# A change to a kernel

A Trainium2 kernel in raw Bass. Each change is traced through the code before it is run; then its result is given, and at the end why.

## The inputs

From the reference program:

~~~python
kernel_name = 'mk_seq_postln_d1_jaxref_r4_b9ac87'
~~~

The reference program's inputs, by name, type and shape:

~~~text
L0_attn_x: float32 [4, 1024, 256]
L0_attn_Wq: float32 [256, 256]
L0_attn_Wk: float32 [256, 256]
L0_attn_Wv: float32 [256, 512]
L0_attn_Wg: float32 [256, 512]
L0_attn_gk_w1: float32 [256, 16]
L0_attn_gk_w2: float32 [16, 256]
L0_attn_gk_b: float32 [256]
L0_attn_Wo: float32 [512, 256]
L0_attn_rms_w: float32 [128]
L0_ffn_w1_w: float32 [1024, 256]
L0_ffn_w1_s: float32 [1024]
L0_ffn_w2_w: float32 [1024, 256]
L0_ffn_w2_s: float32 [1024]
L0_ffn_h1_w: float32 [1024, 1024]
L0_ffn_h1_s: float32 [1024]
L0_ffn_h2_w: float32 [1024, 1024]
L0_ffn_h2_s: float32 [1024]
L0_ffn_w3_w: float32 [256, 1024]
L0_ffn_w3_s: float32 [256]
~~~

## The kernel

This version passes the check below. Parts that the changes do not touch are left out, as marked.

~~~python
import numpy as np
import concourse.bass as bass
from concourse import mybir
from contextlib import ExitStack
F32 = mybir.dt.float32
F32R = mybir.dt.float32r
I32 = mybir.dt.int32
ALU = mybir.AluOpType
ACT = mybir.ActivationFunctionType
AX = mybir.AxisListType.X
P = 128
B, T, D = 4, 1024, 256
H, HK, HV = 4, 64, 128
LR = 16
DV = H * HV
C = 128
NT = T // C
TOK = B * C
KC = D // P
HP = H // 2
G = HP * B
LEVELS = 7
HID = 1024
MC = HID // P
EPS = 1e-5
GATE_NORM = 16.0
NQ = HP * 8
NL = HP * 7
NG = 15
N123 = 2 * KC * HID + MC * D
NH = MC * HID
LOOKS = 4
NCHECK = NT * LOOKS
CW = (N123 + 2 * NH) // NCHECK
def level_masks():
    m = np.zeros((P, LEVELS, 64), np.float32)
    for l in range(LEVELS):
        s = 1 << l
        for col in range(64):
            block = col // s
            m[2 * s * block:2 * s * block + s, l, col] = 1.0
    return m
def build(nc, x, xT, w_attn, w_o, gk1, gk2, gk_b, rms_w, w123, wh1, wh2, s_in, w3_s, consts, level_mask, out):
    ctx = ExitStack()
    with ctx:
        def sem(name):
            return ctx.enter_context(nc.semaphore(name))
        def sb_in(scope):
            return lambda name, shape, dt=F32: scope.enter_context(nc.sbuf_tensor(name, shape, dt))
        sb = sb_in(ctx)
        ps = ctx.enter_context(nc.psum_tensor("ps", [P, 8, 512], F32))
# ... lines 52 to 57 left out
        def x1_tile(t):
            return x1[:, bass.ds(t * (B * D), B * D)]
        def x1_row(t, b):
            return x1[:, bass.ds(t * (B * D) + b * D, D)]
# ... lines 62 to 85 left out
        xs = a_("xs", [P, KC, TOK])
# ... lines 87 to 95 left out
        q2 = a_("q2", [P, G, 2, C])
# ... lines 97 to 123 left out
        tot_at = {l: sum(G * (C >> m) for m in range(1, l)) for l in range(1, LEVELS + 1)}
        def total(l):
            n = C >> l
            if l == 0:
                return decay[:, :, :]
            flat = tot[:, :, :].rearrange("p g c -> p (g c)")
            return flat[:, tot_at[l]:tot_at[l] + G * n].rearrange("p (g n) -> p g n", g=G)
# ... lines 131 to 147 left out
        dw = nc.dram_tensor("dw", [P, N123 + 2 * NH], F32, kind="Internal").ap()
# ... lines 149 to 160 left out
        flag_done = sem("flag_done")
        zeroed = sem("zeroed")
        gk1_split = sem("gk1_split")
        w_split = sem("w_split")
        x_in = sem("x_in")
        xtok_in = sem("xtok_in")
        x_split = sem("x_split")
        g_done = sem("g_done")
        g_out = sem("g_out")
        ln_g = sem("ln_g")
        neg_g = sem("neg_g")
        act_chain = sem("act_chain")
        w_hi = sem("w_hi")
        decay_ready = sem("decay_ready")
        q_ready = sem("q_ready")
        k_ready = sem("k_ready")
        tot_ready = sem("tot_ready")
        qk_ready = sem("qk_ready")
        lev_done = sem("lev_done")
        lev_out = sem("lev_out")
        diag_done = sem("diag_done")
        diag_out = sem("diag_out")
        kt_done = sem("kt_done")
        kt_out = sem("kt_out")
# ... lines 185 to 227 left out
        block = ctx.enter_context(nc.Block())
        passed = {nc.vector.engine: sem("passed_dve"), nc.gpsimd.engine: sem("passed_pool")}
        def wait_alone(eng, semaphore, value):
            eng.wait_ge(semaphore, value)
            eng.sem_inc(passed[eng.engine], 1)
        def g_vg(t, j):
            return t * NG + (7 + j)
        def g_next(t, j):
            return t * NG + (15 + j)
        @block.sync
        def _(sp):
            sp.dma_start(xs[:], xT[0]).then_inc(x_in, 16)
            sp.dma_start(raw_gk1, gk1).then_inc(gates_in, 16)
            sp.dma_start(gk2_sb[:], gk2).then_inc(gates_in, 16)
            sp.dma_start(gkb_sb[:], gk_b).then_inc(gates_in, 16)
            sp.dma_start(raw_attn[:, :, 0:2 * D], w_attn[:, :, 0:2 * D]).then_inc(wqk_in, 16)
            sp.dma_start(raw_attn[:, :, 2 * D:], w_attn[:, :, 2 * D:]).then_inc(wrest_in, 16)
            sp.dma_start(raw_o, w_o).then_inc(wrest_in, 16)
            sp.dma_start(cst[:], consts).then_inc(consts_in, 16)
            sp.dma_start(masks[:], level_mask).then_inc(consts_in, 16)
            sp.dma_start(rms[:], rms_w.partition_broadcast(P)).then_inc(consts_in, 16)
            sp.dma_start(w3s[:], w3_s.partition_broadcast(P)).then_inc(consts_in, 16)
            sp.dma_start(scales[:], s_in).then_inc(consts_in, 16)
            sp.dma_start(dw[:, 0:N123], w123).then_inc(w123_copied, 16)
            sp.wait_ge(w123_copied, 16)
            def stage_piece(t, i, free=True):
                if free:
                    sp.wait_ge(checked, t * LOOKS + i - 1)
                sp.dma_start(stage[:, i % 2, :], dw[:, bass.ds(t * LOOKS * CW + i * CW, CW)]).then_inc(stage_in[i % 2], 16)
            def tile_loads(t, more_x=True, first=False):
                stage_piece(t, 0, free=not first)
                stage_piece(t, 1, free=not first)
                if more_x:
                    sp.wait_ge(x_split, t + 1)
                    sp.dma_start(xs[:], xT[bass.ds(t + 1, 1)].rearrange("o p c n -> (o p) c n")).then_inc(x_in, 16)
                else:
                    stage_piece(t, 2)
                    stage_piece(t, 3)
                if not first:
                    sp.wait_ge(y_out, t * B)
                sp.dma_start(xtok[:], x[:, bass.ds(t * C, C), :].rearrange("b p d -> p b d")).then_inc(xtok_in, 16)
                if more_x:
                    stage_piece(t, 2)
                    stage_piece(t, 3)
            tile_loads(0, first=True)
            sp.dma_start(w123r[:].bitcast(F32), dw[:, 0:N123]).then_inc(w123_in, 16)
            sp.dma_start(dw[:, N123:N123 + NH], wh1).then_inc(wh_copied, 16)
            sp.dma_start(dw[:, N123 + NH:], wh2).then_inc(wh_copied, 16)
            tile_loads(1)
            sp.wait_ge(wh_copied, 32)
            with sp.Fori(2, NT - 1) as t:
                tile_loads(t)
            tile_loads(NT - 1, more_x=False)
            sp.wait_ge(g_done, g_vg(NT - 1, 8))
            sp.wait_ge(lev_out, NT * NL)
            sp.dma_start(wh1r[:].bitcast(F32), dw[:, N123:N123 + NH].rearrange("p (c n) -> p c n", c=MC)).then_inc(wh1_in, 16)
            sp.wait_ge(o_done, NT * B)
            sp.dma_start(wh2r[:].bitcast(F32), dw[:, N123 + NH:].rearrange("p (c n) -> p c n", c=MC)).then_inc(wh2_in, 16)
            with sp.Fori(0, NT) as t:
                sp.wait_ge(y2_ready, t + 1)
                sp.dma_start(out[:, bass.ds(t * C, C), :].rearrange("b p d -> p b d"),
                             x1_tile(t).rearrange("p (b d) -> p b d", b=B)).then_inc(stored, 16)
            sp.wait_ge(stored, 16 * NT)
        @block.tensor
        def _(pe):
            def split_product(dst, pairs):
                n = 3 * len(pairs)
                i = 0
                for w_hi, w_lo, x_h, x_l in pairs:
                    for a, b in ((w_hi, x_h), (w_hi, x_l), (w_lo, x_h)):
                        last = nc.tensor.matmul(dst, a, b, start=i == 0, stop=i == n - 1)
                        i += 1
                return last
            def feature_group(n, j, t_is_first=False):
                if not (t_is_first and j < 3):
                    pe.wait_ge(g_out, n - 2)
                bank = bank_g[j % 3]
# ... lines 305 to 307 left out
                elif j < 3:
                    pe.wait_ge(g_out, n - j + 1)
                    m = j - 1
                    last = nc.tensor.matmul(ps[:, bank, :], gk2_sb[:, m * P:(m + 1) * P], r_sb,
                                            start=True, stop=True)
                else:
                    off = (j - 3) * P
                    last = split_product(ps[:, bank, :], [
# ... lines 316 to 318 left out
            def token_group(t, j):
                pe.wait_ge(g_out, g_vg(t, j) - 2)
                b = j % B
                off = 2 * D if j < B else 4 * D
                last = split_product(ps[:, bank_g[(7 + j) % 3], :], [
                    (x_hi[:, c, b * C:(b + 1) * C], x_lo[:, c, b * C:(b + 1) * C],
                     wa_hi[:, c, off:off + DV], wa_lo[:, c, off:off + DV]) for c in range(KC)])
                last.then_inc(g_done, 1)
            def level(t, l, first=False):
                s = 1 << l
                for hp in range(HP):
                    pe.wait_ge(q_ready, t * NQ + HP * l + hp + 1)
                    if l == 0:
                        pe.wait_ge(g_out, t * NG + 7)
                        if not first:
                            pe.wait_ge(st_out, t * B - 1 + hp)
                    else:
                        pe.wait_ge(k_ready, t * NL + HP * (l - 1) + hp + 1)
                        pe.wait_ge(lev_out, t * NL + HP * (l - 1) + hp + 1)
                    for b in range(B):
                        g = hp * B + b
                        right = q2[:, g, :, :].rearrange("p h (n s) -> p h n s", s=2 * s)[:, :, :, s:2 * s]
                        last = nc.tensor.matmul(ps[:, bank_s[hp], b * C:(b + 1) * C], k[:, g, :], right,
                                                start=True, stop=True)
                    last.then_inc(lev_done, 1)
            def diag(t):
                pe.wait_ge(qk_ready, t + 1)
                for g in range(G):
                    last = nc.tensor.matmul(ps[:, bank_x, 2 * g:2 * g + 2], qk[:, g, :], select,
                                            start=True, stop=True)
                last.then_inc(diag_done, 1)
            def transpose_o(t, b):
                if b == 0:
                    pe.wait_ge(diag_out, t + 2)
                else:
                    pe.wait_ge(ogt_lo_out, t * B + b)
                pe.wait_ge(og_ready, t * B + b + 1)
                for h in range(H):
                    last = nc.tensor.transpose(ps[:, bank_x, h * P:(h + 1) * P],
                                               og[:, b, h * P:(h + 1) * P], ident)
                last.then_inc(ogt_done, 1)
            def project_o(t, b):
                pe.wait_ge(ogt_lo_out, t * B + b + 1)
                if b >= 2:
                    pe.wait_ge(y_out, t * B + b - 1)
                split_product(ps[:, bank_o[b % 2], 0:D], [
                    (ogt_hi[:, h, :], ogt_lo[:, h, :], wo_hi[:, h, :], wo_lo[:, h, :])
                    for h in range(H)]).then_inc(wo_done, 1)
            def transpose_k(t):
                for hp in range(HP):
                    pe.wait_ge(lev_out, t * NL + NL - HP + hp + 1)
                    pe.wait_ge(k_ready, t * NL + NL - HP + hp + 1)
                    for b in range(B):
                        g = hp * B + b
                        last = nc.tensor.transpose(ps[:, bank_s[hp], b * P:(b + 1) * P], k[:, g, :], ident)
                    last.then_inc(kt_done, 1)
            def attend(t, b, first):
                if b == 0:
                    pe.wait_ge(q_ready, t * NQ + NQ)
                    pe.wait_ge(g_out, g_vg(t, 3) + 1)
                    pe.wait_ge(diag_out, t + 1)
                    if first:
                        pe.wait_ge(zeroed, 4)
                    else:
                        pe.wait_ge(y_out, t * B)
                        pe.wait_ge(st_out, t * B)
                if b >= 2:
                    pe.wait_ge(o_out, t * B + b - 1)
                for hp in range(HP):
                    g = hp * B + b
                    for par in range(2):
                        h = 2 * hp + par
                        dst = ps[:, bank_o[b % 2], h * HV:(h + 1) * HV]
                        nc.tensor.matmul(dst, q2[:, g, par, :], state[:, g, par, :], start=True, stop=False)
                        last = nc.tensor.matmul(dst, att[:, g, par, :], v[:, b, h * HV:(h + 1) * HV],
                                                start=False, stop=True)
                last.then_inc(o_done, 1)
            def new_state(t, b):
                pe.wait_ge(kt_out, t * HP + HP)
                if b >= 2:
                    pe.wait_ge(st_out, t * B + b - 1)
                for hp in range(HP):
                    g = hp * B + b
                    last = nc.tensor.matmul(ps[:, bank_s[b % 2], hp * 2 * HV:(hp + 1) * 2 * HV], kt[:, g, :],
                                            v[:, b, hp * 2 * HV:(hp + 1) * 2 * HV], start=True, stop=True)
                last.then_inc(st_done, 1)
            def transpose_x1(src):
                for c in range(KC):
                    for b in range(B):
                        last = nc.tensor.transpose(ps[:, 6 + c, b * C:(b + 1) * C], src(b, c), ident)
                    last.then_inc(tp_done, 1)
            def tile(t, first=False, last=False):
                if first:
                    pe.wait_ge(w_split, 2)
                    pe.wait_ge(consts_in, 5 * 16)
                token_group(t, 0)
                level(t, 0, first)
                diag(t)
                token_group(t, 1)
                level(t, 1)
                token_group(t, 2)
                if not first:
                    transpose_o(t - 1, 0)
                for b in range(3):
                    level(t, 2 + b)
                    if not first:
                        project_o(t - 1, b)
                        transpose_o(t - 1, b + 1)
                    if b < 2:
                        token_group(t, 3 + b)
                level(t, 5)
                if not first:
                    project_o(t - 1, 3)
                token_group(t, 5)
                level(t, 6)
                token_group(t, 6)
                token_group(t, 7)
                if last:
                    pe.wait_ge(lev_out, NT * NL)
                    transpose_x1(lambda b, c: x1[:, b * D + c * P:b * D + (c + 1) * P])
                    for b in range(B):
                        attend(t, b, first)
                    return
                transpose_k(t)
                nxt = lambda j: feature_group(g_next(t, j), j)
                attend(t, 0, first)
                pe.wait_ge(x_split, t + 2)
                nxt(0)
                new_state(t, 0)
                attend(t, 1, first)
                nxt(1)
                nxt(2)
                new_state(t, 1)
                attend(t, 2, first)
                nxt(3)
                new_state(t, 2)
                attend(t, 3, first)
                nxt(4)
                new_state(t, 3)
                nxt(5)
                nxt(6)
# ... lines 460 to 472 left out
            def ffn(exact):
                as_is = (lambda a: a) if exact else (lambda a: a.bitcast(F32))
                def product(dst, w, h_hi, h_lo, m, ready):
                    n = w.shape[1]
                    for c in range(n):
                        ready(c)
                        for half in (h_hi, h_lo):
                            last = nc.tensor.matmul(
                                dst, as_is(w[:, c, m * P:(m + 1) * P]), as_is(half[:, c, :]),
                                start=c == 0 and half is h_hi, stop=c == n - 1 and half is h_lo)
                    return last
                def last_heads(b):
                    pe.wait_ge(og_ready, (NT - 1) * B + b + 1)
                    if b == 0:
                        pe.wait_ge(o_out, NT * B)
                    else:
                        pe.wait_ge(ogt_lo_out, (NT - 1) * B + b)
                    for h in range(H):
                        last = nc.tensor.transpose(ps[:, bank_o[0], h * P:(h + 1) * P],
                                                   og[:, b, h * P:(h + 1) * P], ident)
                    last.then_inc(ogt_done, 1)
                def last_project(b):
                    pe.wait_ge(ogt_lo_out, (NT - 1) * B + b + 1)
                    if b:
                        pe.wait_ge(y_out, (NT - 1) * B + b)
                    split_product(ps[:, bank_o[1], 0:D], [
                        (ogt_hi[:, h, :], ogt_lo[:, h, :], wo_hi[:, h, :], wo_lo[:, h, :])
                        for h in range(H)]).then_inc(wo_done, 1)
                def ffn_tile(t, first=False, last=False):
                    for m in range(MC):
# ... lines 503 to 510 left out
                        def ready(c):
                            if m == 0:
                                pe.wait_ge(tp_lo, t * KC + c + 1)
                        bank = pair_1[m % 3]
                        product(ps[:, bank, :], w1r, x1t_hi, x1t_lo, m, ready)
                        product(ps[:, bank + 1, :], w2r, x1t_hi, x1t_lo, m,
                                lambda c: None).then_inc(f1_done, 1)
                        if first and 3 <= m < 7:
                            last_project(m - 3)
# ... lines 520 to 528 left out
                        def ready(c):
                            if m == 0:
                                pe.wait_ge(lo_ready, t * 3 * MC + c + 1)
# ... lines 532 to 536 left out
                        def ready(c):
                            if m == 0:
                                pe.wait_ge(lo_ready, t * 3 * MC + MC + c + 1)
# ... lines 540 to 570 left out
        def _(act):
            chain = [0]
            def evacuate(n, j, dst, func, **kw):
                act.wait_ge(g_done, n + 1)
                nc.scalar.activation(dst, ps[0:dst.shape[0], bank_g[j % 3], :], func, **kw).then_inc(g_out, 1)
            def half(hp):
                return slice(hp * B, (hp + 1) * B)
            def feature_out(n, j, t=None):
                if j == 0:
                    if t is not None:
                        act.wait_ge(x1_done, t)
                    evacuate(n, j, r_sb, ACT.Copy)
                elif j < 3:
                    evacuate(n, j, gl[:, half(j - 1), :].rearrange("p b c -> p (b c)"), ACT.Identity,
                             bias=gkb_sb[:, j - 1:j])
                elif j < 5:
                    evacuate(n, j, q[:, half(j - 3), :].rearrange("p b c -> p (b c)"), ACT.Copy,
                             scale=HK ** -0.5)
                else:
                    evacuate(n, j, k[:, half(j - 5), :].rearrange("p b c -> p (b c)"), ACT.Copy)
            def softplus(t, n, first=False):
                act.preload_act_table_set("natural_log_exp_and_others")
                act.wait_ge(g_out, n)
                if not first:
                    act.wait_ge(diag_done, t)
                nc.scalar.activation(ex[:], gl[:], ACT.Abs).then_inc(act_chain, 1)
                act.wait_ge(act_chain, t * 2 + 1)
                nc.scalar.activation(ex[:], ex[:], ACT.Exp, scale=-1.0).then_inc(act_chain, 1)
                act.wait_ge(act_chain, t * 2 + 2)
                nc.scalar.activation(ex[:], ex[:], ACT.Ln, bias=1.0).then_inc(ln_g, 1)
            def decays(t):
                act.wait_ge(neg_g, t + 1)
                nc.scalar.activation(decay[:], ex[:], ACT.Exp, scale=1.0 / GATE_NORM).then_inc(decay_ready, 1)
            def hi_o(t, b):
                act.wait_ge(ogt_done, t * B + b + 1)
                nc.scalar.activation(ogt_hi[:].rearrange("p h c -> p (h c)"), ps[:, bank_x, :],
                                     ACT.Copy).then_inc(ogt_hi_out, 1)
            def v_out(t, b):
                evacuate(g_vg(t, b), 7 + b, v[:, b, :], ACT.Copy)
            def gate_out(t, b):
                evacuate(g_vg(t, 4 + b), 11 + b, gate[:, b, :], ACT.Silu)
            def square(t, b):
                act.wait_ge(o_done, t * B + b + 1)
                if b:
                    act.wait_ge(o_out, t * B + b)
                nc.scalar.activation(sq[:], ps[:, bank_o[b % 2], :], ACT.Square).then_inc(sq_done, 1)
            def x1_hi(t):
                for c in range(KC):
                    act.wait_ge(tp_done, t * KC + c + 1)
                    nc.scalar.activation(x1t_hi[:, c, :], ps[:, 6 + c, :], ACT.Copy).then_inc(tp_hi, 1)
            def root_heads(t):
                act.wait_ge(rms_in, t + 1)
                nc.scalar.activation(sroot, smean, ACT.Sqrt).then_inc(rms_root, 1)
            def normed_heads(t):
                act.wait_ge(rrms_done, t + 1)
                for b in range(B):
                    for h in range(H):
                        o_h = og[:, b, h * HV:(h + 1) * HV]
                        op = nc.scalar.activation(o_h, o_h, ACT.Copy, scale=rrms[:, b * H + h:b * H + h + 1])
                    op.then_inc(og_ready, 1)
            def round_piece(t, i, first=False):
                act.wait_ge(stage_in[i % 2], t * (LOOKS // 2 * 16) + (i // 2 + 1) * 16)
                if not first:
                    act.wait_ge(checked, t * LOOKS + i)
                nc.scalar.activation(rounded[:], stage[:, i % 2, :], ACT.Copy).then_inc(rounded_done, 1)
            def tile(t, first=False, last=False):
                v_out(t, 0)
                if not first:
                    root_heads(t - 1)
                    normed_heads(t - 1)
                v_out(t, 1)
                if last:
                    round_piece(t, 0)
                v_out(t, 2)
                if not first:
                    hi_o(t - 1, 0)
                for b in range(1, 4):
                    if not first:
                        hi_o(t - 1, b)
                    if b < 3:
                        (v_out if b == 1 else gate_out)(t, 3 if b == 1 else 0)
                    if last:
                        round_piece(t, b)
                if not last:
                    round_piece(t, 0, first)
                for b in range(1, 4):
                    gate_out(t, b)
                if not first:
                    act.wait_ge(ln_in, t)
                    nc.scalar.activation(sdev, vare, ACT.Sqrt).then_inc(ln_root, 1)
                if last:
                    x1_hi(0)
                    for b in range(B):
                        square(t, b)
                    return
                for hp in range(HP):
                    act.wait_ge(kt_done, t * HP + hp + 1)
                    nc.scalar.activation(kt[:, half(hp), :].rearrange("p b c -> p (b c)"),
                                         ps[:, bank_s[hp], :], ACT.Copy).then_inc(kt_out, 1)
                nxt = lambda j: feature_out(g_next(t, j), j, None if first else t)
                square(t, 0)
                nxt(0)
                round_piece(t, 1)
                square(t, 1)
                round_piece(t, 2)
                nxt(1)
                nxt(2)
                softplus(t + 1, g_next(t, 3))
                round_piece(t, 3)
                square(t, 2)
                nxt(3)
                decays(t + 1)
                square(t, 3)
                nxt(4)
                nxt(5)
                nxt(6)
            act.wait_ge(gates_in, 3 * 16)
            for j in range(3):
                feature_out(j, j)
            softplus(0, 3, first=True)
            for j in range(3, 7):
                feature_out(j, j)
            decays(0)
            tile(0, first=True)
            with act.Fori(1, NT - 1) as t:
                tile(t)
            tile(NT - 1, last=True)
            def hi_part(t, m):
                act.wait_ge(ha_ready, t * MC + m + 1)
                nc.scalar.activation(ha_hi[:, m, :], hf[:, m % 2, :], ACT.Copy).then_inc(hi1_ready, 1)
            def gelu(t, layer, m):
                j = layer * MC + m
                act.wait_ge(f23_done, t * 2 * MC + (j - MC) + 1)
                act.wait_ge(lo_ready, t * 3 * MC + j - 1)
                nc.scalar.activation(hf[:, m % 2, :], ps[:, m % 4, :], ACT.Gelu,
                                     scale=scales[:, layer + 1, m:m + 1]).then_inc(gelu_done, 1)
            def last_heads_hi(b):
                act.wait_ge(ogt_done, (NT - 1) * B + b + 1)
                nc.scalar.activation(ogt_hi[:].rearrange("p h c -> p (h c)"), ps[:, bank_o[0], :],
                                     ACT.Copy).then_inc(ogt_hi_out, 1)
            def root_y2(n):
                act.wait_ge(ln2_in, n)
                nc.scalar.activation(sdev, vare, ACT.Sqrt).then_inc(ln2_root, 1)
            def ffn_tile(t, first=False, last=False):
                for m in range(MC):
                    if first and 3 <= m < 7:
                        last_heads_hi(m - 3)
                    act.wait_ge(f1_done, t * MC + m + 1)
                    if not (first and m < 2):
                        act.wait_ge(ha_ready, t * MC + m - 1)
                    nc.scalar.activation(sil[:, m % 2, :], ps[:, pair_1[m % 3], :], ACT.Silu,
# ... lines 722 to 725 left out
                if first:
                    act.wait_ge(ln_in, NT)
                    nc.scalar.activation(sdev, vare, ACT.Sqrt).then_inc(ln_root, 1)
                else:
                    root_y2(t)
                for m in range(MC):
# ... lines 732 to 743 left out
        def _(dve):
            def split_x(t):
                dve.wait_ge(x_in, t * 16 + 16)
                nc.vector.tensor_copy(x_hi[:], xs[:]).then_inc(xh_done, 1)
                dve.wait_ge(xh_done, t + 1)
                nc.vector.tensor_tensor(x_lo[:], xs[:], x_hi[:].bitcast(F32), ALU.subtract).then_inc(x_split, 1)
            def start_q(t, hp, n_q):
                dve.wait_ge(g_out, n_q)
                dve.wait_ge(decay_ready, t + 1)
                for par in range(2):
                    rows, gs = slice(par * HK, (par + 1) * HK), slice(hp * B, (hp + 1) * B)
                    op = nc.vector.tensor_tensor(q2[rows, gs, par, :], q[rows, gs, :], decay[rows, gs, :],
                                                 ALU.mult)
                op.then_inc(q_ready, 1)
            def level(t, l, first=False):
                s = 1 << l
                n = C // (2 * s)
                for hp in range(HP):
                    gs = slice(hp * B, (hp + 1) * B)
                    dve.wait_ge(lev_done, t * NL + HP * l + hp + 1)
                    dve.wait_ge(q_ready, t * NQ + HP * l + hp + 1)
                    if l or hp or not first:
                        dve.wait_ge(lev_out, t * NL + HP * l + hp)
                    if l == 1:
                        dve.wait_ge(diag_out, t + 1)
                    if l:
                        dve.wait_ge(tot_ready, t * LEVELS + l)
                    for par in range(2):
                        rows = slice(par * HK, (par + 1) * HK)
                        left = total(l)[rows, gs].rearrange("p g (n two) -> p g n two", two=2)[:, :, :, 0:1]
                        right = q2[rows, gs, par, :].rearrange("p g (n s) -> p g n s", s=2 * s)[:, :, :, s:2 * s]
                        op = nc.vector.tensor_tensor(right, right, left.to_broadcast([HK, B, n, s]), ALU.mult)
                    op.then_inc(q_ready, 1)
                    dst = att[:, gs, :, :].rearrange("p g h (n s) -> p (g h) n s", s=2 * s)[:, :, :, s:2 * s]
                    src = ps[:, bank_s[hp], :].rearrange("p (g n s) -> p g n s", n=n, s=s)
                    msk = masks[:, l, :].bitcast(I32).rearrange("p (o n s) -> p o n s", o=1, s=s)
                    nc.vector.copy_predicated(dst, msk.to_broadcast([P, 2 * B, n, s]), src).then_inc(lev_out, 1)
            def diagonal(t):
                dve.wait_ge(lev_out, t * NL + HP)
                wait_alone(dve, diag_done, t + 1)
                src = ps[:, bank_x, 0:2 * G].rearrange("p (g o) -> p g o", o=1)
                msk = ident.bitcast(I32).rearrange("p (o c) -> p o c", o=1)
                nc.vector.copy_predicated(att[:].rearrange("p g h c -> p (g h) c"),
                                          msk.to_broadcast([P, 2 * G, C]),
                                          src.to_broadcast([P, 2 * G, C])).then_inc(diag_out, 1)
            def inverse_roots(t):
                dve.wait_ge(rms_root, t + 1)
                nc.vector.reciprocal(rrms, sroot).then_inc(rrms_done, 1)
            def normed_heads(t):
                dve.wait_ge(rrms_done, t + 1)
                for b in range(B):
                    o_h = og[:, b, :].rearrange("p (h n) -> p h n", h=H)
                    sc = rrms[:, b * H:(b + 1) * H].rearrange("p (h o) -> p h o", o=1)
                    nc.vector.tensor_tensor(o_h, o_h, sc.to_broadcast([P, H, HV]), ALU.mult).then_inc(og_ready, 1)
            def lo_o(t, b):
                dve.wait_ge(ogt_hi_out, t * B + b + 1)
                nc.vector.tensor_tensor(ogt_lo[:].rearrange("p h c -> p (h c)"), ps[:, bank_x, :],
                                        ogt_hi[:].bitcast(F32).rearrange("p h c -> p (h c)"),
                                        ALU.subtract).then_inc(ogt_lo_out, 1)
            def residual(t, b, bank=None):
                if b == 0:
                    dve.wait_ge(xtok_in, t * 16 + 16)
                dve.wait_ge(wo_done, t * B + b + 1)
                bank = bank_o[b % 2] if bank is None else bank
                nc.vector.tensor_tensor(y[:, b, :], ps[:, bank, 0:D], xtok[:, b, :],
                                        ALU.add).then_inc(y_out, 1)
                dve.wait_ge(y_out, t * B + b + 1)
                nc.vector.bn_stats(stats[:, b, :], y[:, b, :]).then_inc(st_stats, 1)
                wait_alone(dve, st_stats, t * B + b + 1)
                nc.vector.bn_aggr(mv[:, b, :], stats[:, b, :]).then_inc(st_aggr, 1)
            def var_eps(n_aggr, done):
                dve.wait_ge(st_aggr, n_aggr)
                nc.vector.tensor_scalar(vare, mv[:, :, 1:2].rearrange("p b o -> p (b o)"), EPS, None,
                                        ALU.add).then_inc(done, 1)
            def norm_rows(src, dst, n_root, root, last_sem, n_rstd):
                dve.wait_ge(root, n_root)
                nc.vector.reciprocal(rstd, sdev).then_inc(rstd_done, 1)
                dve.wait_ge(rstd_done, n_rstd)
                for b in range(B):
                    op = nc.vector.tensor_scalar(dst(b), src(b), mv[:, b, 0:1], rstd[:, b:b + 1],
                                                 ALU.subtract, ALU.mult)
                op.then_inc(last_sem, 1)
            def finish_x1(t):
                norm_rows(lambda b: y[:, b, :], lambda b: x1_row(t, b), t + 1, ln_root, x1_done, t + 1)
            def neg_gate(t):
                dve.wait_ge(ln_g, t + 1)
                nc.vector.scalar_tensor_tensor(ex[:], gl[:], 0.0, ex[:], ALU.min, ALU.subtract).then_inc(neg_g, 1)
            def heads_out(t, b):
                dve.wait_ge(gw_ready, t * B + b + 1)
                dve.wait_ge(sq_done, t * B + b + 1)
                nc.vector.tensor_tensor(og[:, b, :], ps[:, bank_o[b % 2], :], gate[:, b, :], ALU.mult)
                nc.vector.tensor_reduce(ssum[:, b * H:(b + 1) * H], sq[:].rearrange("p (h n) -> p h n", h=H),
                                        AX, ALU.add).then_inc(o_out, 1)
            def state_out(t, b):
                dve.wait_ge(st_done, t * B + b + 1)
                if b == 0:
                    dve.wait_ge(tot_ready, t * LEVELS + LEVELS)
                for hp in range(HP):
                    g = hp * B + b
# ... lines 843 to 849 left out
            def head_means(t):
                dve.wait_ge(o_out, t * B + B)
                nc.vector.tensor_scalar(smean, ssum, 1.0 / HV, EPS, ALU.mult, ALU.add).then_inc(rms_in, 1)
            def x1_lo(t):
                for c in range(KC):
                    dve.wait_ge(tp_hi, t * KC + c + 1)
                    nc.vector.tensor_tensor(x1t_lo[:, c, :], ps[:, 6 + c, :], x1t_hi[:, c, :].bitcast(F32),
                                            ALU.subtract).then_inc(tp_lo, 1)
            def flag():
                dve.wait_ge(checked, NCHECK)
                nc.vector.tensor_reduce(flag_p, unequal, AX, ALU.max).then_inc(flag_local, 1)
                dve.wait_ge(flag_all, 1)
                nc.vector.tensor_scalar(flag_i[:], flag_f, 0.0, None, ALU.is_gt).then_inc(flag_done, 1)
            def look(t, i):
                dve.wait_ge(rounded_done, t * LOOKS + i + 1)
                nc.vector.scalar_tensor_tensor(rounded[:].bitcast(F32), stage[:, i % 2, :], 1.0,
                                               rounded[:].bitcast(F32), ALU.mult, ALU.not_equal,
                                               accum_out=unequal[:, bass.ds(t * LOOKS + i, 1)]).then_inc(checked, 1)
            def tile(t, first=False, last=False):
                if not first:
                    inverse_roots(t - 1)
                level(t, 0, first)
                diagonal(t)
                level(t, 1)
                if last:
                    look(t, 0)
                if not first:
                    lo_o(t - 1, 0)
                for b in range(3):
                    level(t, 2 + b)
                    if not first:
                        residual(t - 1, b)
                        lo_o(t - 1, b + 1)
                    if last:
                        look(t, b + 1)
                level(t, 5)
                if not last:
                    look(t, 0)
                if not first:
                    residual(t - 1, 3)
                    var_eps(t * B, ln_in)
                level(t, 6)
                if last:
                    flag()
                else:
                    dve.wait_ge(g_done, g_vg(t, 8))
                    split_x(t + 1)
                if not first:
                    finish_x1(t - 1)
                if last:
                    x1_lo(0)
                    for b in range(B):
                        heads_out(t, b)
                    head_means(t)
                    return
                heads_out(t, 0)
                state_out(t, 0)
                look(t, 1)
                heads_out(t, 1)
                state_out(t, 1)
                look(t, 2)
                neg_gate(t + 1)
                look(t, 3)
                heads_out(t, 2)
                state_out(t, 2)
                dve.wait_ge(o_done, t * B + B)
                start_q(t + 1, 0, g_next(t, 4))
                state_out(t, 3)
                start_q(t + 1, 1, g_next(t, 5))
                heads_out(t, 3)
                head_means(t)
            split_x(0)
            dve.wait_ge(gates_in, 3 * 16)
            dve.wait_ge(zeroed, 4)
            nc.vector.tensor_copy(gk1_hi[:, :, 0:LR], raw_gk1).then_inc(gk1_split, 1)
            dve.wait_ge(gk1_split, 1)
            nc.vector.tensor_tensor(gk1_lo[:, :, 0:LR], raw_gk1, gk1_hi[:, :, 0:LR].bitcast(F32),
                                    ALU.subtract).then_inc(gk1_split, 1)
            dve.wait_ge(wqk_in, 16)
            nc.vector.tensor_copy(wa_hi[:, :, 0:2 * D], raw_attn[:, :, 0:2 * D]).then_inc(w_hi, 1)
            dve.wait_ge(w_hi, 1)
            nc.vector.tensor_tensor(wa_lo[:, :, 0:2 * D], raw_attn[:, :, 0:2 * D],
                                    wa_hi[:, :, 0:2 * D].bitcast(F32), ALU.subtract).then_inc(w_split, 1)
            dve.wait_ge(wrest_in, 32)
            nc.vector.tensor_copy(wa_hi[:, :, 2 * D:], raw_attn[:, :, 2 * D:]).then_inc(w_hi, 1)
            nc.vector.tensor_copy(wo_hi[:], raw_o).then_inc(w_hi, 1)
            dve.wait_ge(w_hi, 3)
            nc.vector.tensor_tensor(wa_lo[:, :, 2 * D:], raw_attn[:, :, 2 * D:],
                                    wa_hi[:, :, 2 * D:].bitcast(F32), ALU.subtract)
            nc.vector.tensor_tensor(wo_lo[:], raw_o, wo_hi[:].bitcast(F32), ALU.subtract).then_inc(w_split, 1)
            neg_gate(0)
            start_q(0, 0, 4)
            start_q(0, 1, 5)
            dve.wait_ge(consts_in, 5 * 16)
            tile(0, first=True)
            with dve.Fori(1, NT - 1) as t:
                tile(t)
            tile(NT - 1, last=True)
            def lo_part(t, layer, m):
                dst = (ha_lo, hb_lo, ha_lo)[layer]
                hi = (ha_hi, hb_hi, ha_hi)[layer]
                if layer == 0:
                    dve.wait_ge(hi1_ready, t * MC + m + 1)
                else:
                    n = t * 2 * MC + (layer - 1) * MC + m + 1
                    dve.wait_ge(gelu_done, n)
                    nc.vector.tensor_copy(hi[:, m, :], hf[:, m % 2, :]).then_inc(hi23_ready, 1)
                    dve.wait_ge(hi23_ready, n)
                nc.vector.tensor_tensor(dst[:, m, :], hf[:, m % 2, :], hi[:, m, :].bitcast(F32),
                                        ALU.subtract).then_inc(lo_ready, 1)
            def last_heads_lo(b):
                dve.wait_ge(ogt_hi_out, (NT - 1) * B + b + 1)
                nc.vector.tensor_tensor(ogt_lo[:].rearrange("p h c -> p (h c)"), ps[:, bank_o[0], :],
                                        ogt_hi[:].bitcast(F32).rearrange("p h c -> p (h c)"),
                                        ALU.subtract).then_inc(ogt_lo_out, 1)
            def norm_y2(t):
                norm_rows(lambda b: xcur[:, b, :], lambda b: x1_row(t, b), t + 1, ln2_root, y2_ready, t + (NT + 1))
            def ffn_tile(t, first=False, last=False):
                if first:
                    inverse_roots(NT - 1)
                    normed_heads(NT - 1)
                for m in range(MC):
                    if first and m >= 4:
                        residual(NT - 1, m - 4, bank_o[1])
                    if first and 3 <= m < 7:
                        last_heads_lo(m - 3)
                    dve.wait_ge(sil_done, t * MC + m + 1)
                    if m >= 2 or not first:
                        dve.wait_ge(lo_ready, t * 3 * MC + m - 1)
                    nc.vector.scalar_tensor_tensor(hf[:, m % 2, :], ps[:, pair_1[m % 3] + 1, :],
                                                   scales[:, 1, m:m + 1], sil[:, m % 2, :], ALU.mult,
                                                   ALU.mult).then_inc(ha_ready, 1)
                    if m:
                        lo_part(t, 0, m - 1)
# ... lines 984 to 995 left out
                for b in range(B):
                    dve.wait_ge(f4_done, t * B + b + 1)
                    nc.vector.tensor_tensor(xcur[:, b, :], ps[:, 4 + b % 2, 0:D], w3s[:], ALU.mult).then_inc(f4_out, 1)
                    dve.wait_ge(f4_out, t * B + b + 1)
                    nc.vector.tensor_tensor(xcur[:, b, :], xcur[:, b, :], x1_row(t, b), ALU.add).then_inc(res2, 1)
# ... lines 1001 to 1009 left out
            norm_y2(NT - 1)
        @block.gpsimd
        def _(pool):
            nc.gpsimd.memset(gk1_hi[:].bitcast(F32), 0.0)
            nc.gpsimd.memset(gk1_lo[:].bitcast(F32), 0.0).then_inc(zeroed, 1)
            nc.gpsimd.memset(q2[:], 0.0).then_inc(zeroed, 1)
            nc.gpsimd.memset(att[:], 0.0).then_inc(zeroed, 1)
            nc.gpsimd.memset(state[:], 0.0).then_inc(zeroed, 1)
            pool.wait_ge(consts_in, 5 * 16)
            def totals(t, l):
                if l == 1:
                    pool.wait_ge(decay_ready, t + 1)
                else:
                    pool.wait_ge(tot_ready, t * LEVELS + (l - 1))
                pairs = total(l - 1).rearrange("p g (n two) -> p g n two", two=2)
                dst = total(l).rearrange("p g (n o) -> p g n o", o=1)
                nc.gpsimd.tensor_tensor(dst, pairs[:, :, :, 0:1], pairs[:, :, :, 1:2],
                                        ALU.mult).then_inc(tot_ready, 1)
            def level(t, l):
                s = 1 << l
                n = C // (2 * s)
                right = total(l).rearrange("p g (n two) -> p g n two", two=2)[:, :, :, 1:2]
                left = k[:].rearrange("p g (n s) -> p g n s", s=2 * s)[:, :, :, 0:s]
                for hp in range(HP):
                    gs = slice(hp * B, (hp + 1) * B)
                    pool.wait_ge(lev_done, t * NL + HP * l + hp + 1)
                    if l:
                        pool.wait_ge(k_ready, t * NL + HP * (l - 1) + hp + 1)
                        pool.wait_ge(tot_ready, t * LEVELS + l)
                    else:
                        pool.wait_ge(qk_ready, t + 1)
                    nc.gpsimd.tensor_tensor(left[:, gs], left[:, gs], right[:, gs].to_broadcast([P, B, n, s]),
                                            ALU.mult).then_inc(k_ready, 1)
            def tile(t, last=False):
                totals(t, 1)
                pool.wait_ge(g_out, t * NG + 7)
                pool.wait_ge(decay_ready, t + 1)
                nc.gpsimd.tensor_tensor(qk[:], q[:], k[:], ALU.mult).then_inc(qk_ready, 1)
                for l in range(LEVELS - last):
                    level(t, l)
                    if l + 2 <= LEVELS - last:
                        totals(t, l + 2)
                if last:
                    pool.wait_ge(flag_local, 1)
                    nc.gpsimd.partition_all_reduce(flag_f, flag_p, P, bass.bass_isa.ReduceOp.max).then_inc(flag_all, 1)
                for b in range(B):
                    pool.wait_ge(g_out, g_vg(t, 4 + b) + 1)
                    g_h = gate[:, b, :].rearrange("p (h n) -> p h n", h=H)
                    w_h = rms[:].rearrange("p (o n) -> p o n", o=1)
                    nc.gpsimd.tensor_tensor(g_h, g_h, w_h.to_broadcast([P, H, HV]), ALU.mult).then_inc(gw_ready, 1)
            with pool.Fori(0, NT - 1) as t:
                tile(t)
            tile(NT - 1, last=True)
            def copy_x1(t):
                nc.gpsimd.tensor_copy(xcur[:].rearrange("p b d -> p (b d)"), x1_tile(t)).then_inc(xcur_ready, 1)
            wait_alone(pool, x1_done, 2)
            copy_x1(1)
            with pool.Fori(2, NT) as t:
                wait_alone(pool, y2_ready, t - 1)
                copy_x1(t)
_OUTS = [((B, T, D), "float32")]
def kernel(**inputs):
    import concourse.bacc as _bacc
    from concourse.bass_utils import run_bass_kernel_spmd as _run
    a = {n: np.ascontiguousarray(v) for n, v in inputs.items()}
    def rows(w, chunks):
        return w.reshape(chunks, P, -1).transpose(1, 0, 2)
    x = a["L0_attn_x"]
    attn = rows(np.concatenate([a["L0_attn_Wq"], a["L0_attn_Wk"], a["L0_attn_Wv"], a["L0_attn_Wg"]], axis=1), KC)
    flat = lambda w: w.reshape(P, -1)
    consts = np.zeros((P, P + 2), np.float32)
    consts[:, :P] = np.eye(P, dtype=np.float32)
    consts[:HK, -2] = 1.0
    consts[HK:, -1] = 1.0
    sent = {
        "x": x,
        "xT": x.reshape(B, NT, C, KC, P).transpose(1, 4, 3, 0, 2).reshape(NT, P, KC, TOK),
        "w_attn": attn,
        "w_o": rows(a["L0_attn_Wo"], H),
# ... lines 1089 to 1103 left out
    for name, v in sent.items():
        v = np.ascontiguousarray(v)
        arrays[f"in_{name}"] = v
        args.append(nc.dram_tensor(f"in_{name}", v.shape, mybir.dt.from_np(v.dtype), kind="ExternalInput").ap())
    for i, (shape, dtype) in enumerate(_OUTS):
        args.append(nc.dram_tensor(f"out_{i}", shape, mybir.dt.from_np(np.dtype(dtype)), kind="ExternalOutput").ap())
# ... lines 1110 to 1113 left out
~~~

## The check

Each version is built for the chip and then run in the instruction-level simulator with its race detector on. The run must end, and the outputs must be finite and agree with the reference within bounds. A version can fail by a data race, a semaphore race, a deadlock, NaN or inf, wrong values, a read of memory that it has not written, or a refusal by the build. The simulator fills memory that was never written with NaN and refuses most reads of bytes that still belong to an earlier tile.

## Change 1, to the kernel above

~~~diff
--- before.py
+++ after.py
@@ -24,8 +24,8 @@
 MC = HID // P
 EPS = 1e-5
 GATE_NORM = 16.0
-NQ = HP * 8
-NL = HP * 7
+NQ = 1 + LEVELS
+NL = HP * LEVELS
 NG = 15
 N123 = 2 * KC * HID + MC * D
 NH = MC * HID
@@ -172,7 +172,7 @@
         act_chain = sem("act_chain")
         w_hi = sem("w_hi")
         decay_ready = sem("decay_ready")
-        q_ready = sem("q_ready")
+        q_ready = [sem("q_ready0"), sem("q_ready1")]
         k_ready = sem("k_ready")
         tot_ready = sem("tot_ready")
         qk_ready = sem("qk_ready")
@@ -236,10 +236,10 @@
             return t * NG + (15 + j)
         @block.sync
         def _(sp):
-            sp.dma_start(xs[:], xT[0]).then_inc(x_in, 16)
             sp.dma_start(raw_gk1, gk1).then_inc(gates_in, 16)
             sp.dma_start(gk2_sb[:], gk2).then_inc(gates_in, 16)
             sp.dma_start(gkb_sb[:], gk_b).then_inc(gates_in, 16)
+            sp.dma_start(xs[:], xT[0]).then_inc(x_in, 16)
             sp.dma_start(raw_attn[:, :, 0:2 * D], w_attn[:, :, 0:2 * D]).then_inc(wqk_in, 16)
             sp.dma_start(raw_attn[:, :, 2 * D:], w_attn[:, :, 2 * D:]).then_inc(wrest_in, 16)
             sp.dma_start(raw_o, w_o).then_inc(wrest_in, 16)
@@ -327,7 +327,7 @@
             def level(t, l, first=False):
                 s = 1 << l
                 for hp in range(HP):
-                    pe.wait_ge(q_ready, t * NQ + HP * l + hp + 1)
+                    pe.wait_ge(q_ready[hp], t * NQ + l + 1)
                     if l == 0:
                         pe.wait_ge(g_out, t * NG + 7)
                         if not first:
@@ -374,7 +374,8 @@
                     last.then_inc(kt_done, 1)
             def attend(t, b, first):
                 if b == 0:
-                    pe.wait_ge(q_ready, t * NQ + NQ)
+                    pe.wait_ge(q_ready[0], t * NQ + NQ)
+                    pe.wait_ge(q_ready[1], t * NQ + NQ)
                     pe.wait_ge(g_out, g_vg(t, 3) + 1)
                     pe.wait_ge(diag_out, t + 1)
                     if first:
@@ -688,9 +689,11 @@
             for j in range(3):
                 feature_out(j, j)
             softplus(0, 3, first=True)
-            for j in range(3, 7):
-                feature_out(j, j)
+            feature_out(3, 3)
+            feature_out(4, 4)
             decays(0)
+            feature_out(5, 5)
+            feature_out(6, 6)
             tile(0, first=True)
             with act.Fori(1, NT - 1) as t:
                 tile(t)
@@ -754,26 +757,31 @@
                     rows, gs = slice(par * HK, (par + 1) * HK), slice(hp * B, (hp + 1) * B)
                     op = nc.vector.tensor_tensor(q2[rows, gs, par, :], q[rows, gs, :], decay[rows, gs, :],
                                                  ALU.mult)
-                op.then_inc(q_ready, 1)
+                op.then_inc(q_ready[hp], 1)
+            def raise_q(t, l):
+                s = 1 << l
+                n = C // (2 * s)
+                dve.wait_ge(q_ready[0], t * NQ + l + 1)
+                if l:
+                    dve.wait_ge(tot_ready, t * LEVELS + l)
+                for par in range(2):
+                    rows, gs = slice(par * HK, (par + 1) * HK), slice(0, B)
+                    left = total(l)[rows, gs].rearrange("p g (n two) -> p g n two", two=2)[:, :, :, 0:1]
+                    right = q2[rows, gs, par, :].rearrange("p g (n s) -> p g n s", s=2 * s)[:, :, :, s:2 * s]
+                    op = nc.vector.tensor_tensor(right, right, left.to_broadcast([HK, B, n, s]), ALU.mult)
+                op.then_inc(q_ready[0], 1)
             def level(t, l, first=False):
                 s = 1 << l
                 n = C // (2 * s)
                 for hp in range(HP):
                     gs = slice(hp * B, (hp + 1) * B)
                     dve.wait_ge(lev_done, t * NL + HP * l + hp + 1)
-                    dve.wait_ge(q_ready, t * NQ + HP * l + hp + 1)
+                    if hp == 0:
+                        raise_q(t, l)
                     if l or hp or not first:
                         dve.wait_ge(lev_out, t * NL + HP * l + hp)
                     if l == 1:
                         dve.wait_ge(diag_out, t + 1)
-                    if l:
-                        dve.wait_ge(tot_ready, t * LEVELS + l)
-                    for par in range(2):
-                        rows = slice(par * HK, (par + 1) * HK)
-                        left = total(l)[rows, gs].rearrange("p g (n two) -> p g n two", two=2)[:, :, :, 0:1]
-                        right = q2[rows, gs, par, :].rearrange("p g (n s) -> p g n s", s=2 * s)[:, :, :, s:2 * s]
-                        op = nc.vector.tensor_tensor(right, right, left.to_broadcast([HK, B, n, s]), ALU.mult)
-                    op.then_inc(q_ready, 1)
                     dst = att[:, gs, :, :].rearrange("p g h (n s) -> p (g h) n s", s=2 * s)[:, :, :, s:2 * s]
                     src = ps[:, bank_s[hp], :].rearrange("p (g n s) -> p g n s", n=n, s=s)
                     msk = masks[:, l, :].bitcast(I32).rearrange("p (o n s) -> p o n s", o=1, s=s)
@@ -918,13 +926,13 @@
                 start_q(t + 1, 1, g_next(t, 5))
                 heads_out(t, 3)
                 head_means(t)
-            split_x(0)
             dve.wait_ge(gates_in, 3 * 16)
-            dve.wait_ge(zeroed, 4)
+            dve.wait_ge(zeroed, 1)
             nc.vector.tensor_copy(gk1_hi[:, :, 0:LR], raw_gk1).then_inc(gk1_split, 1)
             dve.wait_ge(gk1_split, 1)
             nc.vector.tensor_tensor(gk1_lo[:, :, 0:LR], raw_gk1, gk1_hi[:, :, 0:LR].bitcast(F32),
                                     ALU.subtract).then_inc(gk1_split, 1)
+            split_x(0)
             dve.wait_ge(wqk_in, 16)
             nc.vector.tensor_copy(wa_hi[:, :, 0:2 * D], raw_attn[:, :, 0:2 * D]).then_inc(w_hi, 1)
             dve.wait_ge(w_hi, 1)
@@ -938,6 +946,7 @@
                                     wa_hi[:, :, 2 * D:].bitcast(F32), ALU.subtract)
             nc.vector.tensor_tensor(wo_lo[:], raw_o, wo_hi[:].bitcast(F32), ALU.subtract).then_inc(w_split, 1)
             neg_gate(0)
+            dve.wait_ge(zeroed, 4)
             start_q(0, 0, 4)
             start_q(0, 1, 5)
             dve.wait_ge(consts_in, 5 * 16)
@@ -1025,28 +1034,39 @@
                 dst = total(l).rearrange("p g (n o) -> p g n o", o=1)
                 nc.gpsimd.tensor_tensor(dst, pairs[:, :, :, 0:1], pairs[:, :, :, 1:2],
                                         ALU.mult).then_inc(tot_ready, 1)
-            def level(t, l):
+            def level(t, l, last):
                 s = 1 << l
                 n = C // (2 * s)
-                right = total(l).rearrange("p g (n two) -> p g n two", two=2)[:, :, :, 1:2]
-                left = k[:].rearrange("p g (n s) -> p g n s", s=2 * s)[:, :, :, 0:s]
+                halves = total(l).rearrange("p g (n two) -> p g n two", two=2)
+                k_left = k[:].rearrange("p g (n s) -> p g n s", s=2 * s)[:, :, :, 0:s]
                 for hp in range(HP):
                     gs = slice(hp * B, (hp + 1) * B)
                     pool.wait_ge(lev_done, t * NL + HP * l + hp + 1)
                     if l:
-                        pool.wait_ge(k_ready, t * NL + HP * (l - 1) + hp + 1)
                         pool.wait_ge(tot_ready, t * LEVELS + l)
                     else:
                         pool.wait_ge(qk_ready, t + 1)
-                    nc.gpsimd.tensor_tensor(left[:, gs], left[:, gs], right[:, gs].to_broadcast([P, B, n, s]),
+                    if hp == 1:
+                        pool.wait_ge(q_ready[1], t * NQ + l + 1)
+                        for par in range(2):
+                            rows = slice(par * HK, (par + 1) * HK)
+                            q_right = q2[rows, gs, par, :].rearrange("p g (n s) -> p g n s", s=2 * s)[:, :, :, s:2 * s]
+                            op = nc.gpsimd.tensor_tensor(q_right, q_right, halves[rows, gs, :, 0:1].to_broadcast([HK, B, n, s]),
+                                                         ALU.mult)
+                        op.then_inc(q_ready[1], 1)
+                    if last and l == LEVELS - 1:
+                        continue
+                    if l:
+                        pool.wait_ge(k_ready, t * NL + HP * (l - 1) + hp + 1)
+                    nc.gpsimd.tensor_tensor(k_left[:, gs], k_left[:, gs], halves[:, gs, :, 1:2].to_broadcast([P, B, n, s]),
                                             ALU.mult).then_inc(k_ready, 1)
             def tile(t, last=False):
                 totals(t, 1)
                 pool.wait_ge(g_out, t * NG + 7)
                 pool.wait_ge(decay_ready, t + 1)
                 nc.gpsimd.tensor_tensor(qk[:], q[:], k[:], ALU.mult).then_inc(qk_ready, 1)
-                for l in range(LEVELS - last):
-                    level(t, l)
+                for l in range(LEVELS):
+                    level(t, l, last)
                     if l + 2 <= LEVELS - last:
                         totals(t, l + 2)
                 if last:
~~~

### Trace

**1. Hunks.**
- a. `NQ` goes from 16 to 8 per tile. `NL` stays 14.
- b. `q_ready` becomes two semaphores, one per `hp`.
- c. SP: the `xs` load moves after the three `gates_in` loads.
- d. PE `level` waits on `q_ready[hp]` at `t*8+l+1`.
- e. PE `attend` waits on both at `t*8+8`.
- f. ACT prologue: `decays(0)` moves between `feature_out(4,4)` and `feature_out(5,5)`. Touches `g_out`, `neg_g`, `decay`.
- g. DVE: `start_q` increments `q_ready[hp]`. `raise_q` scales `q2` for hp 0 only, and holds the `tot_ready` wait.
- h. DVE prologue: `split_x(0)` moves after the gk1 split, `zeroed` 4 becomes 1, and `zeroed` 4 moves before `start_q(0,0,4)`.
- i. Pool `level` scales `q2` for hp 1 and increments `q_ready[1]`. It skips the k update at the last tile's level 6. The loop runs all 7 levels.

Partly left out: feature_group, ffn, ffn_tile, kernel, state_out, and the PE prologue (lines 460 to 472). These are not guessed at.

**2. Counts of `q_ready[0]`.** Only DVE increments it: `start_q` once and `raise_q` seven times, 8 per tile.
- t=0: start gives 1, levels 0..6 give 2..8. PE level l needs l+1 and `attend` needs 8.
- t=3: start gives 25, end 32.
- t=7: start gives 57, end 64, equal to `7*8+8`.
The counts match every wait.

**3. Counts of `q_ready[1]`.** Can two engines' increments meet the same wait? DVE increments it in `start_q(t,1)`, Pool seven times.
- Pool's increment at level l follows `pool.wait_ge(q_ready[1], t*NQ+l+1)`. At l=0 only DVE's start increment can supply that value, so Pool's first increment comes after it.
- DVE's next increment (t+1) follows `dve.wait_ge(o_done, t*B+B)`. `attend(t,0)` waited `q_ready[1] >= t*8+8`, so all seven Pool increments precede it.
- In the last tile the q update stands before `continue`, so level 6 gives 64.
Each value has a single possible producer.

**4. `q2` hp 1 accesses on Pool.**
- Against PE reading `right` at level l: `pool.wait_ge(lev_done, t*NL+HP*l+hp+1)` covers it. The PSUM page states that matmuls complete in program order, so the increment on the last one covers all four.
- Against PE's level l+1 read: it waits on `q_ready[1]` at l+2.
- Against Pool's own earlier level: the wait at `t*NQ+l+1`.
- Against `memset(q2)`: `zeroed` 4 precedes `start_q`, whose increment precedes Pool's first update.

**5. Does the single increment on par 1 cover par 0?** par 0 uses partitions 0–63 and par 1 uses 64–127. The Trainium skill's "GPSIMD Engine Reference" warns that consecutive Pool instructions are no barrier between the Q7 cores. The same page states that an instruction completes only when all eight cores report, idle cores included, and each core starts instruction N+1 only after its share of N. Cores 0–3 therefore report on par 1 after finishing par 0. On that account the increment covers both writes. The two ops touch disjoint partitions, so they do not conflict with each other.

**6. `halves` reads.** `total(l)` for l ≥ 1 is covered by `pool.wait_ge(tot_ready, t*LEVELS+l)`. In the last tile, `l+2 <= 6` produces totals 1..6, reaching 49+6=55, and level 6 needs 55. `total(0)` is `decay`, and `pool.wait_ge(decay_ready, t+1)` stands earlier in `tile`.

**7. Is `decay` overwritten while Pool reads it?** `decays(t+1)` follows ACT's `square(t,2)`, which waits on `o_done`. That follows `attend`'s wait for `q_ready[1] >= t*8+8`, which is Pool's level 6 increment, issued after the wait on level 0's increment. `tot` for t+1 is written after `decay_ready` t+2, which is later than both engines' last reads for the `q2` and `k` updates through the same `o_done` chain.

**8. Waits removed from DVE for hp 1.** The `q_ready` and `tot_ready` waits are gone. The remaining `copy_predicated` reads only `ps[bank_s[1]]`, `masks` and writes `att`, under `lev_done` and `lev_out`. It needs neither removed wait. `raise_q` now runs before the `lev_out` and `diag_out` waits, which guard `att`, a buffer it does not touch. `state_out` keeps its own `tot_ready` wait at `t*7+7`.

**9. `k_ready` counts.** The last tile previously skipped level 6 and still does through `continue`, so it gives 12 increments. PE level 6 hp 1 needs `98+10+2=110`, and the total is 98+12=110. The k wait moved below the q update but still precedes the k write. The `qk_ready` wait at l=0 is kept.

**10. Deadlock in steady state.**
- Pool level l hp 1 needs `lev_done`. PE level l hp 1 needs `q_ready[1]` l+1, `k_ready` and `lev_out`, all from level l−1.
- `totals(t,l+2)` comes after Pool level l and is needed by DVE at level l+2, as before.
- Last tile: Pool level 6 needs `lev_done` 112 from PE level 6, which precedes PE's `attend`. `flag_local` comes from DVE's `flag()` after DVE level 6. DVE then waits `flag_all`, which Pool gives after its level 6, and that depends on no later DVE work. `attend` needs 64 and gets it.
The chain has no cycle.

**11. ACT prologue.** `decays(0)` waits on `neg_g` 1. DVE's `neg_gate(0)` needs `ln_g` 1 from `softplus(0,3)`, issued earlier, and the weight loads. `feature_out(3,3)` and `(4,4)` need `g_done` 4 and 5. The PE groups need weights split by DVE before `neg_gate`, and `g_out >= n-2`. Group 5 needs 3 and group 6 needs 4, both given before `decays`. `start_q(0,1,5)` needs `g_out` 5 and `decay_ready` 1, both available. All `g_out` increments remain on ACT in the same order. `decays` reads `ex` and writes `decay`, untouched by its new neighbours.

**12. DVE prologue.** `zeroed` 1 comes from the `gk1_lo` memset, which follows the `gk1_hi` memset. By step 5's completion rule both are done. All four increments come from Pool in order. `att` is first written at DVE level 0, after `zeroed` 4. `state` is covered likewise, and `attend` keeps its own wait. `split_x(0)` waits on `x_in` 16, which has one DMA in flight: the next `xs` load waits on `x_split` 1. `gates_in` is waited at the full 48. PE's waits on `x_split` and `gk1_split` are counts that do not depend on this order.

**13. Legality of the new Pool op.** All operands are SBUF fp32, with both inputs and the output starting at partition 0 or 64 with 64 partitions. Free dims are `[B, n, s]`, with a broadcast of the same form as the k update. At l=6 the shape is [64,4,1,64] from `total(6)` of width 2. Column 0 is the left-half total, the same factor as DVE's `left`. `halves[rows, gs, :, 0:1]` is an ordinary four-dim slice. No new memory is allocated, and one semaphore is added out of the 256 on the core, of which some are reserved. Whether Pool accepts a start partition of 64 is something the Trainium skill does not say beyond core k owning partitions 16k..16k+15, and 64 is a core boundary. `q2` is declared without a dtype argument, so it is plain F32.

**14. Weighing.** No fault is certain. The riskiest new access is Pool's par 0 write to `q2`, signalled only by the par 1 increment, followed by PE's read. It is closed by `op.then_inc(q_ready[1], 1)` with `pe.wait_ge(q_ready[hp], t*NQ+l+1)`. A race report there, or on `gk1_hi` under `zeroed` 1, is the remaining risk. The version is forecast to pass.

Verdict before the run: it passes the check (chance of passing: 80 in 100).

### Result

The version failed with a data race.

~~~text
RaceCondition: Serialization hazard (Pool instruction with Q7 core 4 reading SBUF partitions 64-79 then Pool instruction with Q7 core 0 reading SBUF partitions 64-79): the earlier instruction is Pool instruction #13 and engine Pool is only synchronized with Pool instructions through #12 when the current instruction issues; two Q7 cores both reading, or both writing, the same 16 SBUF partitions at the same time can corrupt data and hang the Pool engine (seen on trn2 hardware). Make the Pool engine wait for the earlier instruction's completion before it issues the current one.
Earlier instruction:
I-6431 :  PL TensorTensor wait:S[qk_ready]>=R[Pool_tmp_6414] out=[dt.float32@k_set:[[1024, 128], [2, 256]]] in=[dt.float32@k_set:[[1024, 128], [2, 256]], dt.float32@decay_set+1:[[1024, 128], [2, 256]]] op=AluOpType.mult  update:S[k_ready]++1
Current instruction:
I-6442 :  PL TensorTensor out=[dt.float32@q2_set+132225:[[2048, 64], [256, 4], [2, 64]]] in=[dt.float32@q2_set+132225:[[2048, 64], [256, 4], [2, 64]], dt.float32@decay_set+66048:[[1024, 64], [2, 256]]] op=AluOpType.mult  update:S[q_ready1]++1
~~~

## Trying a fix

The message pairs the level 0, `hp` 0 update of `k` (I-6431, 128 partitions) with the `par` 1 update of `q2` (I-6442, 64 partitions from partition 64). Q7 cores are counted from the operand's start partition. Core 4 therefore reads partitions 64-79 for I-6431 and core 0 reads them for I-6442. The wait on `q_ready[1]` does not await I-6431, so Pool is synchronized only through #12. Change 1 set this off with `rows = slice(par * HK, (par + 1) * HK)` on Pool; steps 5 and 13 took partition 64 as core 4's. The following `k` update has the same clash in reverse. A repair must keep one core per partition. Starting both `par` updates at partition 0 mends both sides; waits would need adding before and after, including the last tile.

~~~diff
--- before.py
+++ after.py
@@ -1050,7 +1050,6 @@
                         pool.wait_ge(q_ready[1], t * NQ + l + 1)
                         for par in range(2):
-                            rows = slice(par * HK, (par + 1) * HK)
-                            q_right = q2[rows, gs, par, :].rearrange("p g (n s) -> p g n s", s=2 * s)[:, :, :, s:2 * s]
-                            op = nc.gpsimd.tensor_tensor(q_right, q_right, halves[rows, gs, :, 0:1].to_broadcast([HK, B, n, s]),
+                            q_right = q2[:, gs, par, :].rearrange("p g (n s) -> p g n s", s=2 * s)[:, :, :, s:2 * s]
+                            op = nc.gpsimd.tensor_tensor(q_right, q_right, halves[:, gs, :, 0:1].to_broadcast([P, B, n, s]),
                                                          ALU.mult)
                         op.then_inc(q_ready[1], 1)
~~~

Both `q2` updates now span 128 partitions from 0, so each core keeps the same 16 partitions as in the `k` updates. The added rows hold zeros from `memset(q2)`, and zero times a finite decay stays zero. PE already reads those rows under the same waits. No count, shape rank or allocation changes. The remaining risk is a second fault in the reordered prologue or the shared `q_ready[1]`, hidden so far; the counts make that unlikely. Chance of passing: 88 in 100.

The patched version passed the check.

The pass bears out the cause and shows no second fault in the check. The patch cures the fault: it changes which core reads each partition and adds no wait. Hp 1 scaling stays on Pool, as the change intended. Given up is the 64-row form: each `par` update now also multiplies 64 rows of zeros. The try's "A repair must keep one core per partition" is too strict: waits on `k_ready` before the `par` 1 update and on `q_ready[1]` after it would also keep the cores apart in time.

## Why change 1 failed

The rule comes from the message: two Q7 cores must not both read, or both write, the same 16 SBUF partitions at the same time. Before the change, DVE scaled both halves of `q2`, and Pool's `qk`, `k` and totals updates all started at partition 0, so consecutive ones kept the same core on each partition without a wait.

The message reports corruption and hangs on trn2; no chip run of this kernel is shown.

The trace in hindsight. Step 13 met the deciding fact, a start partition of 64, and closed on "64 is a core boundary". A boundary is not enough: cores are counted from the operand's start partition, so cores 0–3 serve the par 1 instruction.

Step 4 listed only accesses to `q2`. No step set the new instruction beside the hp 0 k update before it, which reads another tensor on the same partitions. No wait on that update's `k_ready` increment stands between the two at any level.

Step 5 treated cores 0–3 as idle in par 1, though its conclusion that the par 1 increment covers par 0 holds with those cores at work too. Step 14 then named the par 0 write to `q2`, or `gk1_hi` under `zeroed` 1, as the remaining risk; the message names neither that write nor `gk1_hi`. The semaphore counts in steps 2, 3, 6, 9 and 10 recount correctly, and the patched version keeps them.

To carry over. When a partition-sliced operation moves to GpSimd, check its start partition. Compare it with that of the Pool instructions before and after it on those partitions, reads of other tensors included. Where the two starts put different cores on the same 16 partitions, find the wait that keeps the pair apart, or give both the same start partition where the added rows allow it.
